# A change to a kernel

A Trainium2 kernel in Tile. Each change is traced through the code before it is run; then its result is given, and at the end why.

## The inputs

The reference program's inputs, by name, type and shape:

~~~text
x: float32 [8, 128, 512]
itok_B_2_6: int32 [8]
itok_B_3_7: int32 [8]
itok_Bx16_0_63: int32 [8, 16]
itok_B_207_1644: int32 [8]
itok_B_0_7: int32 [8]
L0_cond_W_gate: float32 [1376, 512]
L0_cond_W_up: float32 [1376, 512]
L0_cond_W_down: float32 [512, 1376]
L0_cond_A_gate: float32 [1, 16, 16, 512]
L0_cond_B_gate: float32 [1, 16, 1376, 16]
L0_cond_A_up: float32 [1, 16, 16, 512]
L0_cond_B_up: float32 [1, 16, 1376, 16]
L0_cond_A_down: float32 [1, 16, 16, 1376]
L0_cond_B_down: float32 [1, 16, 512, 16]
L0_ffn_base_W: float32 [512, 512]
L0_ffn_router_W: float32 [8, 512]
L0_ffn_lora_A: float32 [8, 512, 16]
L0_ffn_lora_B: float32 [8, 16, 512]
L1_cond_A: float32 [8, 512, 16]
L1_cond_B: float32 [8, 16, 512]
L1_ffn_A: float32 [8, 16, 512]
L1_ffn_B: float32 [8, 512, 16]
L1_ffn_Wr: float32 [8, 512]
L1_ffn_br: float32 [8]
L2_cond_Wq: float32 [4096, 512]
L2_cond_Wk: float32 [1024, 512]
L2_cond_Wv: float32 [1024, 512]
L2_cond_Wo: float32 [512, 4096]
L2_cond_q_norm_w: float32 [128]
L2_cond_k_norm_w: float32 [128]
L2_cond_k_cache: float32 [64, 32, 8, 128]
L2_cond_v_cache: float32 [64, 32, 8, 128]
L2_ffn_W: float32 [512, 512]
L2_ffn_b: float32 [512]
L2_ffn_A: float32 [512, 32]
L2_ffn_Bmat: float32 [32, 512]
L2_ffn_LiMEs: float32 [8, 32]
L3_cond_W: float32 [512, 512]
L3_cond_Wr: float32 [8, 512]
L3_cond_A: float32 [8, 16, 512]
L3_cond_B: float32 [8, 512, 16]
L3_ffn_A_w: float32 [512, 512]
L3_ffn_B_w: float32 [512, 512]
L3_ffn_Wq_w: float32 [16, 512]
L3_ffn_keys: float32 [64, 16]
~~~

## The kernel

This version passes the check below. Parts that the changes do not touch are left out, as marked.

~~~python
import itertools
import math
from contextlib import ExitStack
from types import SimpleNamespace
import concourse.bass as bass
import concourse.tile as tile
from concourse import bass_isa, mybir
from concourse._compat import with_exitstack
F32 = mybir.dt.float32
I32 = mybir.dt.int32
AF = mybir.ActivationFunctionType
ALU = mybir.AluOpType
AX = mybir.AxisListType
PSUM = bass.MemoryType.PSUM
P = 128
NB = 8
NT = NB * P
D = 512
DC = D // P
TG = NT // 512
FF = 1376
NF = (FF + P - 1) // P
HQ, HK, HD = 32, 8, 128
L = 512
LK = L + P
NQ = 8
GK = HK // NQ
REP = HQ // HK
# ... lines 29 to 40 left out
def forward(ctx: ExitStack, tc: tile.TileContext, a: dict, out: bass.AP):
    nc = tc.nc
    pe, act, dve, pool, sp = nc.tensor, nc.scalar, nc.vector, nc.gpsimd, nc.sync
    def mm(o, lhsT, rhs, start, stop):
        pe.matmul(o, lhsT, rhs, start=start, stop=stop)
    const = ctx.enter_context(tc.tile_pool(name="const", bufs=1))
# ... lines 47 to 52 left out
    rp = c1.enter_context(tc.tile_pool(name="rp", bufs=1, side="right"))
    x = xpool.tile([P, DC, NT], F32, tag="x", name="x")
    w3T, wB3T, A2T = (
        nc.dram_tensor(n, shape, F32, kind="Internal").ap()
        for n, shape in (("w3_turned", (D, D)), ("wB3_turned", (D, P)), ("A2_turned", (32, D)))
    )
    late_weights = [
        (a["base3"][d * P : (d + 1) * P, :], w3T[:, d * P : (d + 1) * P].rearrange("(b i) (q j) -> q i b j", i=32, j=32))
        for d in range(DC)
    ]
    late_weights.append((a["wB3"], wB3T.rearrange("(b i) (q j) -> q i b j", i=32, j=32)))
    late_weights.append((
        a["A2"].rearrange("(c p) r -> p c r", p=P), A2T.rearrange("i (c q j) -> q i c j", q=4, j=32)
# ... lines 66 to 73 stand in the diff
    cg = ExitStack()
    st = cg.enter_context(tc.tile_pool(name="st", bufs=2))
    def gate_weights(f, by=sp, parts=(slice(0, DC),)):
        fw = min(P, FF - f * P)
        fs = slice(f * P, f * P + fw)
        ws = [st.tile([P, DC, P], F32, tag="w" + n, name=f"w{n}_{f}") for n in "gu"]
        for cs in parts:
            for n, w in zip("gu", ws):
                by.dma_start(w[:, cs, :fw], a[f"W{n}T"].rearrange("(c p) o -> p c o", p=P)[:, cs, fs])
        return ws
    ids0_i = const.tile([P, NB], I32, tag="lora_ids_i", name="lora_ids_i")
    for c in range(DC):
        for t in (slice(0, 256), slice(256, 512)) if c == 0 else (slice(0, 512),):
            sp.dma_start(x[:, c, t], a["xT"][c * P : (c + 1) * P, t])
        if c == 0:
            first = gate_weights(0, act, (slice(0, 1), slice(1, 2), slice(2, DC)))
        if c == 1:
            sp.dma_start(ids0_i, a["lora_ids"].partition_broadcast(P))
    sp.dma_start(x[:, :, 512:NT], a["xT"].rearrange("(c p) t -> p c t", p=P)[:, :, 512:NT])
    second = gate_weights(1)
    eps = const.tile([P, 1], F32, tag="eps", name="eps")
    pool.memset(eps, EPS_RMS)
    nought = w0.tile([P, NT // 4], F32, tag="tdm", name="nought")
    dve.memset(nought, 0.0)
    ramp = w0.tile([P, P], F32, tag="ramp", name="ramp")
    p_div32 = const.tile([P, 1], F32, tag="p_div32", name="p_div32")
# ... lines 100 to 106 left out
    within32 = w0.tile([P, 32], F32, tag="within32", name="within32")
    dve.transpose(within32, ramp[:, 0:32])
    p_mod32 = within32[:, 0:1]
    def of_partition(name, l, scalar, op, r=None):
        t = const.tile([P, 1], F32, tag=name, name=name)
# ... lines 112 to 117 left out
    p_mod16 = of_partition("p_mod16", upper, -16.0, ALU.mult, p_mod32)
    p_div16 = of_partition("p_div16", p_div32, 2.0, ALU.mult, upper)
    part = of_partition("part", p_div32, 32.0, ALU.mult, p_mod32)
    ident = const.tile([P, P], F32, tag="ident", name="ident")
    block16 = const.tile([P, 8], F32, tag="block16", name="block16")
    dve.tensor_scalar(block16, eight, p_div16, None, ALU.is_equal)
    def ints(name, n, where=const):
        ti = where.tile([P, n], I32, tag=name + "_i", name=name + "_i")
# ... lines 126 to 130 left out
    def rows(name, n, where=const):
# ... lines 132 to 134 left out
    ids0 = const.tile([P, NB], F32, tag="lora_ids", name="lora_ids")
    dve.tensor_copy(ids0, ids0_i)
    sel8 = const.tile([P, 8], F32, tag="sel8", name="sel8")
    dve.tensor_tensor(sel8, ids0, block16, ALU.mult)
    row0 = const.tile([P, 1], F32, tag="row0", name="row0")
    dve.tensor_reduce(row0, sel8, AX.X, ALU.add)
    dve.tensor_scalar(row0, row0, 16.0, p_mod16, ALU.mult, ALU.add)
    row0_i = const.tile([P, 1], I32, tag="row0_i", name="row0_i")
    rows_known = dve.tensor_copy(row0_i, row0)
    dve.tensor_scalar(ident, ramp, part, None, ALU.is_equal)
    half16 = const.tile([P, 8], F32, tag="half16", name="half16")
    dve.tensor_scalar(half16, block16, 0.5, None, ALU.mult)
    block32 = const.tile([P, 4], F32, tag="block32", name="block32")
    dve.tensor_scalar(block32, eight[:, 0:4], p_div32, None, ALU.is_equal)
    lower = const.tile([P, 8, 8], F32, tag="lower", name="lower")
    dve.tensor_tensor(
        lower,
        eight.unsqueeze(1).to_broadcast([P, 8, 8]),
        eight.unsqueeze(2).to_broadcast([P, 8, 8]),
        ALU.is_lt,
    )
    ids1 = ints("adapter_ids", NB)
# ... lines 157 to 163 stand in the diff
    }
# ... lines 165 to 171 stand in the diff
            lang.unsqueeze(2).to_broadcast([P, NB, 8]),
            ALU.is_equal,
        )
        yield dve.tensor_scalar(bias3, bias3, 5.0, None, ALU.mult)
        for what, order in (("v", "p (b c j) -> p b c j"), ("k", "p (b j c) -> p b c j")):
            selp = w0.tile([P, NB, 4, 4], F32, tag="selp", name="selp_" + what)
            yield dve.tensor_tensor(
                selp,
                table.rearrange(order, b=NB, c=4),
                block32.unsqueeze(1).unsqueeze(1).to_broadcast([P, NB, 4, 4]),
                ALU.mult,
            )
            page = const.tile([P, NB * 4], F32, tag="page", name="page_" + what)
            yield dve.tensor_reduce(page.rearrange("p (b c) -> p b c", c=4), selp, AX.X, ALU.add)
            yield dve.tensor_scalar(page, page, 32.0, p_mod32, ALU.mult, ALU.add)
            for qd in range(NQ):
                yield dve.tensor_scalar(kvrow[what][:, qd, :], page, float(NQ), float(qd), ALU.mult, ALU.add)
    def load_small(dst_pool, name, shape, src, tag=None, bufs=None):
        kw = {} if bufs is None else {"bufs": bufs}
        t = dst_pool.tile(shape, F32, tag=tag or name, name=name, **kw)
        sp.dma_start(t, src)
        return t
# ... lines 194 to 217 stand in the diff
            if bias is not None:
                lb = sm.tile(n8, F32, tag="lg", name=f"lg_{tag}_{g}")
                dve.tensor_tensor(lb, lg, bias[:, g * HB : (g + 1) * HB, :], ALU.add)
                lg = lb
            mx = sm.tile([P, HB], F32, tag="mx", name=f"mx_{tag}_{g}")
            dve.tensor_reduce(mx, lg, AX.X, ALU.max)
            e = sm.tile(n8, F32, tag="e", name=f"e_{tag}_{g}")
            dve.tensor_tensor(e, lg, mx.unsqueeze(2).to_broadcast(n8), ALU.subtract)
            act.activation(e, e, AF.Exp)
            if topk:
                by = lg if topk == "logits" else e
                n88 = [P, HB, 8, 8]
                me = by.unsqueeze(3).to_broadcast(n88)
                other = by.unsqueeze(2).to_broadcast(n88)
# ... lines 232 to 234 left out
                dve.tensor_tensor(r2, other, me, ALU.is_equal)
                dve.tensor_tensor(r2, r2, lower.unsqueeze(1).to_broadcast(n88), ALU.mult)
                dve.tensor_tensor(r1, r1, r2, ALU.add)
                rank = sm.tile(n8, F32, tag="rank", name=f"rank_{tag}_{g}")
                dve.tensor_reduce(rank, r1, AX.X, ALU.add)
                dve.scalar_tensor_tensor(e, rank, 2.0, e, ALU.is_lt, ALU.mult)
            s = sm.tile([P, HB], F32, tag="s", name=f"s_{tag}_{g}")
            dve.tensor_reduce(s, e, AX.X, ALU.add)
            dve.tensor_scalar(s, s, 1.0 / mult, None, ALU.mult)
            dve.reciprocal(s, s)
            dve.tensor_tensor(e, e, s.unsqueeze(2).to_broadcast(n8), ALU.mult)
            mw = sm.tile([P, HB, P], F32, tag="mw", name=f"mw_{tag}_{g}", bufs=1)
            dve.tensor_tensor(
                mw.rearrange("p i (e r) -> p i e r", r=16),
                M[g][:, :, 0:128].rearrange("p i (e r) -> p i e r", r=16),
                e.unsqueeze(3).to_broadcast([P, HB, 8, 16]),
# ... lines 251 to 253 left out
        def mix(g, bank):
            pt = bank([P, HB, P], f"midTp_{tag}_{g}")
            for i in range(HB):
                pe.transpose(pt[:, i, :], E[g][:, i, :], ident)
            T[g] = sm.tile([P, 512], F32, tag="midT", name=f"midT_{tag}_{g}")
            act.copy(T[g], pt.rearrange("p i t -> p (i t)"))
        def outs(g, os, bank):
            tok = slice(g * 512, (g + 1) * 512)
            for o in os:
                ps = bank([P, 512], f"eo_{tag}_{g}_{o}")
                if base is not None:
                    for c in range(DC):
                        mm(ps, base[:, c, o * P : (o + 1) * P], yT[:, c, tok], c == 0, False)
                mm(ps, wB[:, o * P : (o + 1) * P], T[g], base is None, True)
                evac(o, tok, ps)
# ... lines 269 to 281 stand in the diff
    wB1 = load_small(ew, "wB1", [P, D], a["wB1"], tag="wB")
    br = rows("br", 8)
    base0 = load_small(wop, "base0", [P, DC, D], chunks(a["base0"]), tag="o7")
    with c0:
        psp = c0.enter_context(tc.tile_pool(name="psp", bufs=8, space=PSUM))
        def gathered(name, n):
            t = w0.tile([P, n], F32, tag=name, name=name)
            pool.indirect_dma_start(
                out=t, out_offset=None, in_=a[name],
                in_offset=bass.IndirectOffsetOnAxis(ap=row0_i[:, 0:1], axis=0),
            )
            return t
        idle = psp.tile([P, NT // 4], F32, tag="mm", name="idle")
        for _ in range(5):
            mm(idle, nought[:, 0:P], nought, True, True)
        Ag, Au = gathered("Ag", D), gathered("Au", D)
# ... lines 298 to 303 stand in the diff
                yield dve.transpose(spare[:, cols], Ad[:, cols])
                for q in range(4):
                    kept(sp.dma_start(
# ... lines 307 to 319 stand in the diff
            k = n // P
            r = w0.tile([P, (n + P - 1) // P, P], F32, tag=tag, name=name)
            kept(sp.dma_start(r[:, 0:k, :], src[0 : k * P].rearrange("(f p) r -> p f r", p=P)))
            if n % P:
                kept(sp.dma_start(r[: n - k * P, k, :], src[k * P : n]))
            return r
        def transposed(t, n, name, tag=None):
            k = (n + P - 1) // P
            r = w0.tile([P, k, P], F32, tag=tag or name, name=name)
            for q in range(0, k, 4):
                m = min(4, k - q)
                ps = psp.tile([P, 4, P], F32, tag="mm", name=f"{name}_{q}")
# ... lines 332 to 335 left out
                act.copy(r[:, q : q + len(full), :], ps[:, 0 : len(full), :])
                if len(full) < m:
                    w = n - (q + m - 1) * P
                    act.copy(r[:w, q + m - 1, :], ps[:w, m - 1, :])
            return r
        def quarter(j):
            return slice(j * NT // 4, (j + 1) * NT // 4)
        def slot(j):
            return slice(j * 32, (j + 1) * 32)
        def mmq(o, lhsT, rhs, start, stop):
            pe.matmul(o, lhsT, rhs, start=start, stop=stop, skip_group_check=True)
        def bank(name):
            return psp.tile([P, 2, NT // 4], F32, tag="mm", name=name)
        def pair_masked(dst, ps):
            dve.tensor_tensor(
                dst.rearrange("p (i t) -> p i t", i=2),
                ps.rearrange("p (i t) -> p i t", i=2),
                half2.unsqueeze(2).to_broadcast([P, 2, P]),
                ALU.mult,
            )
        half2 = w0.tile([P, 2], F32, tag="half2", name="half2")
        dve.tensor_reduce(half2, half16.rearrange("p (j i) -> p i j", i=2), AX.X, ALU.add)
        tgm = w0.tile([P, NT // 4], F32, tag="tgm", name="tgm")
        tum = w0.tile([P, NT // 4], F32, tag="tum", name="tum")
        def lora_in():
            AT = [transposed(t, D, n) for t, n in ((Ag, "AgT"), (Au, "AuT"))]
            ps = bank("t")
            for k in range(2):
                for c in range(DC):
                    for j in range(4):
                        mmq(ps[slot(j), k, :], AT[k][:, c, slot(j)], x[:, c, quarter(j)], k == 0 and c == 0, c == DC - 1)
            pair_masked(tgm, ps[:, 0, :])
            pair_masked(tum, ps[:, 1, :])
        h = w0.tile([P, NF, NT], F32, tag="h", name="h")
        def gates(f, ws, between):
            fw = min(P, FF - f * P)
# ... lines 372 to 382 left out
        xs = ypool.tile([P, TG, 4, 2, NT // 4], F32, tag="y", name="xs0")
        def token_blocks(g):
            return [x[:, 2 * i : 2 * i + 2, quarter(2 * g + j)] for i in range(2) for j in range(2)]
        def token_sums(g):
            b11, b12, b21, b22 = token_blocks(g)
            t1, t2, t3, t4 = (xs[:, g, k] for k in range(4))
            for o, l, r in ((t1, b12, b11), (t2, b22, t1), (t3, b22, b12), (t4, b21, t2)):
                kept(dve.tensor_tensor(o, l, r, ALU.subtract))
        def weight_sums(f, ws, by=pool):
            fw = min(P, FF - f * P)
# ... lines 393 to 401 left out
        def gates_by_seven(f, A, meanwhile):
            fw = min(P, FF - f * P)
            fs = slice(f * P, f * P + fw)
# ... lines 405 to 408 left out
            def new(name, g):
                return st.tile([P, NT // 4], F32, tag=f"{name}{g}", name=f"{name}_{f}_{g}", bufs=1)[:fw]
            B = []
            for g in range(TG):
                b11, _, b21, b22 = token_blocks(g)
                t1, t2, t3, t4 = (xs[:, g, k] for k in range(4))
# ... lines 415 to 417 left out
                kept(act.copy(p1, one[:, 0]))
                into(two[:, 0], s2, t2, True)
                into(two[:, 1], s1, t1, False)
# ... lines 421 to 432 left out
            for (W, t), at in (((Bg, tgm), ((0, 0), (1, 1))), ((Bu, tum), ((2, 0), (1, 0)))):
                for g in range(TG):
                    for i, (k, h_) in enumerate(at):
                        j = 2 * g + i
                        mmq(B[g][k][:, h_], W[slot(j), fs], t[slot(j), :], False, True)
            for g, (one, two, six, p1, u, _, _, _) in enumerate(B):
# ... lines 439 to 446 left out
        def lora_gates(f, banks):
            fw = min(P, FF - f * P)
            fs = slice(f * P, f * P + fw)
            for k, (B, t) in enumerate(((Bg, tgm), (Bu, tum))):
                for j in range(4):
                    mmq(banks[j][:fw, k, :], B[slot(j), fs], t[slot(j), :], False, True)
            for j in range(4):
                sg = st.tile([P, NT // 4], F32, tag=f"g{1 + j % 2}{j // 2}", name=f"sg_{f}_{j}", bufs=1)
                act.activation(sg[:fw], banks[j][:fw, 0, :], AF.Silu)
                dve.tensor_tensor(h[:fw, f, quarter(j)], sg[:fw], banks[j][:fw, 1, :], ALU.mult)
        NH = NF // 2
        LAST = FF - (NF - 1) * P
        wd, wl = [], []
        def down_loaded():
            for k in range(2):
                os_ = slice(2 * k * P, (2 * k + 2) * P)
                t = w0.tile([P, NF, 2 * P], F32, tag=f"wd{k}", name=f"wd_{k}")
                kept(sp.dma_start(
                    t[:, 0 : NF - 1, :],
                    a["WdT"][0 : (NF - 1) * P, os_].rearrange("(f p) o -> p f o", p=P),
                ))
                kept(sp.dma_start(t[:LAST, NF - 1, :], a["WdT"][(NF - 1) * P : FF, os_]))
                kept(sp.dma_start(t[LAST:, NF - 1, :], Bd[slot(0), os_]))
                wd.append(t)
        def last_loaded():
            wl.append([wd[k][:, NF - 1, :] for k in range(2)])
            both = w0.tile([P, 2, D], F32, tag="Bu", name="wl_12")
            ends = [w0.tile([P, 2 * P], F32, tag=t, name=f"wl_3_{t}") for t in ("tgm", "tum")]
            wl.extend([[both[:, i, 2 * k * P : (2 * k + 2) * P] for k in range(2)] for i in range(2)])
            wl.append(ends)
            for t, h_ in ((both[:, 0], slice(0, D)), (both[:, 1], slice(0, D)), (ends[0], slice(0, 2 * P)), (ends[1], slice(2 * P, D))):
                kept(sp.dma_start(t[:LAST], a["WdT"][(NF - 1) * P : FF, h_]))
            for q, t, h_ in ((1, both[:, 0], slice(0, D)), (2, both[:, 1], slice(0, D)), (3, ends[0], slice(0, 2 * P)), (3, ends[1], slice(2 * P, D))):
                kept(sp.dma_start(t[LAST:], Bd[slot(q), h_]))
# ... lines 481 to 492 left out
        def h_sums(g, t, held=lambda: None):
# ... lines 494 to 496 left out
            t1, t2, t4 = (t[:, n] for n in range(3))
            for o, l, r in ((t1, b12, b11), (t2, b22, t1), (t4, b21, t2)):
                kept(dve.tensor_tensor(o, l, r, ALU.subtract))
            held((b11, b21, b22, t1, t2, b12, t4))
            kept(dve.tensor_tensor(b12, b22, b12, ALU.subtract))
        kept = tc.keep_in_program_order
        with tc.issue_after(rows_known.ins):
            for g in range(TG):
                token_sums(g)
            A = weight_sums(1, second, dve)
        banks = gates(0, first, lora_in)
        lora_gates(0, banks)
        rot, angles, turn_angles = rotary(tc, rp, w0, lens, part, rows, kept)
        tabled = tables()
        turning = turned_by_parts(h)
# ... lines 512 to 519 stand in the diff
                down_loaded()
            if f == NF // 2:
                AW = [down_weights(0, wop.tile([P, 3, NH, P], F32, tag="os", name="wds_0"))]
        cg.close()
        st = c0.enter_context(tc.tile_pool(name="st2", bufs=2, reuse_waits="tile"))
        ranks_turned.append(loaded(down_turned, FF, "AdT", "Bg"))
        last_loaded()
        w11 = const.tile([P, 136], F32, tag="w11", name="w11")
        def weights_turned():
            for n in range(0, len(late_weights), 2):
                ts = []
                for i, (src, _) in enumerate(late_weights[n : n + 2]):
                    t = w0.tile([P, 2, D], F32, tag=("Ad", "Bg")[i], name=f"late_{n + i}")
# ... lines 533 to 536 left out
                for (_, dst), (t, m) in zip(late_weights[n : n + 2], ts):
                    kept(dve.transpose(t[:, 1, :m], t[:, 0, :m]))
                    for q in range(4):
                        kept(sp.dma_start(dst[q], t[32 * q : 32 * q + 32, 1, :m].rearrange("i (b j) -> i b j", j=32)))
                yield
        def ranks_to_ranks(wb1T):
            ps = psp.tile([P, 136], F32, tag="mm", name="w11p")
            for c in range(DC):
                mm(ps, wb1T[:, c, :], wmr1[:, c, :], c == 0, c == DC - 1)
            act.copy(w11, ps)
        tdm = w0.tile([P, NT // 4], F32, tag="tdm", name="tdm")
        def lora_down(AdT):
            ps = bank("td")
            for f in range(NF):
                fw = min(P, FF - f * P)
                for j in range(4):
                    mmq(ps[slot(j), 0, :], AdT[:fw, f, slot(j)], h[:fw, f, quarter(j)], f == 0, f == NF - 1)
            pair_masked(tdm, ps[:, 0, :])
            for j in range(4):
                act.copy(h[LAST:, NF - 1, quarter(j)], tdm[slot(j), :])
        class Down:
            def __init__(self, g, k):
                self.g, self.k = g, k
                self.even, self.odd = (bank(f"dn_{g}_{k}_{j}") for j in range(2))
                self.p1, self.u = (
                    st.tile([P, NT // 4], F32, tag=n, name=f"{n}_dn_{g}_{k}") for n in ("dp", "du")
# ... lines 563 to 568 left out
            def begin(self):
                a11, b11 = AW[self.k][0], HB_[self.g][0]
                self.into(self.even[:, 0], a11, b11, True)
                kept(act.copy(self.p1, self.even[:, 0]))
            def go_on(self):
                a11, a12, a22, s1, s2, s3, s4 = AW[self.k]
                b11, b21, b22, t1, t2, t3, t4 = HB_[self.g]
                u, p1, even, odd = self.u, self.p1, self.even, self.odd
                self.into(odd[:, 1], s1, t1, True)
# ... lines 578 to 585 left out
                for (i, j), ps in self.c.items():
                    q = 2 * self.g + j
                    mmq(ps, wl[q][self.k][:, i * P : (i + 1) * P], h[:, NF - 1, quarter(q)], False, True)
            def out(self):
                for (i, j), ps in self.c.items():
                    y = y0[:, 2 * self.k + i, quarter(2 * self.g + j)]
                    if (i, j) == (0, 0):
                        act.copy(y, ps)
# ... lines 594 to 596 left out
            return psp.tile(shape, F32, tag="mm", name=name)
        HB_ = []
# ... lines 599 to 606 left out
        h_sums(0, ypool.tile([P, 3, NH, NT // 4], F32, tag="y", name="hs_0"), meanwhile)
        turning = weights_turned()
        downs[0].go_on()
        next(turning)
        downs[1].go_on()
        h_sums(1, st.tile([P, 3, NH, NT // 4], F32, tag="hs", name="hs_1", bufs=1), HB_.append)
        y0 = ypool.tile([P, DC, NT], F32, tag="y", name="y0")
# ... lines 614 to 619 left out
        next(turning)
        mids0, route0, mix0, outs0 = experts("l0", wmr0, "probs", 2.0, None, wB0, base0, y0, add_to_x)[:4]
# ... lines 622 to 625 left out
        next(turning)
# ... lines 627 to 629 left out
    psa = ExitStack()
    with psa:
        c2 = psa.enter_context(ExitStack())
        ps_ = psa.enter_context(tc.tile_pool(name="psa", bufs=2, space=PSUM, reuse_waits="tile"))
        sums = nc.dram_tensor("sums", (HQ * NB // REP, REP * P), F32, kind="Internal").ap()
        def small_bank(shape, name):
            return ps_.tile(shape, F32, tag="av", name=name)
# ... lines 637 to 655 stand in the diff
        mids0(1, small_bank)
# ... lines 657 to 673 stand in the diff
        c1.close()
        cl = ExitStack()
        late = cl.enter_context(tc.tile_pool(name="late", bufs=1, side="right"))
        def bank(tag, shape, name):
            return ps_.tile(shape, F32, tag=tag, name=name, bufs=2 if tag == "av" else 3)
        def room(tag, shape, name):
            return (ypool if tag == "y" else wop).tile(shape, F32, tag=tag, name=name)
        def end_of(in_order):
            return ending(
                tc, a, out, x, ident, bias3, experts, late,
                lambda shape, name: ww.tile(shape, F32, tag="q7", name=name),
                lambda shape, name: ww.tile(shape, F32, tag="qs", name=name), room, chunks, mm, late_turned, in_order,
            )
        y2, end = att.run(late, end_of, bank, lambda: sp.dma_start(kept, x))
        c2.close()
        c3 = ExitStack()
        w3 = c3.enter_context(tc.tile_pool(name="w3", bufs=1, reuse_waits="tile"))
        ex["sm"] = c3.enter_context(tc.tile_pool(name="sm3", bufs=2, side="right", reuse_waits="tile"))
        end.open3(w3, ex["sm"])
        end.layer2(y2, bank, do=range(NB - 2, NB))
    redo_i = const.tile([P, 1], I32, tag="redo_i", name="redo_i")
    def sums_checked(behind):
        odd, all_ = (w3.tile([P, HQ * NB], F32, tag=t, name=t) for t in ("odd", "all"))
        sp.dma_start(all_, sums.rearrange("n (a c) -> (n a) c", c=HQ * NB))
# ... lines 698 to 700 left out
        some = const.tile([P, 1], F32, tag="some", name="some")
        dve.tensor_reduce(some, odd, AX.X, ALU.max)
        anyone = const.tile([P, 1], F32, tag="anyone", name="anyone")
# ... lines 704 to 708 left out
        end.layer3(lambda tag, shape, name: psp.tile(shape, F32, tag="mm", name=name), sums_checked)
    cl.close()
    redo = nc.values_load(redo_i[0:1, 0:1], min_val=0, max_val=1)
    with tc.If(redo > 0):
        sp.dma_start(x, kept)
        y2 = attention_any(tc, a, x, ident, lens, kvrow, part, ww, wop, ypool, eps, rows, chunks, mm)
        with ExitStack() as c3:
            late = c3.enter_context(tc.tile_pool(name="late_a", bufs=1, side="right"))
            w3 = c3.enter_context(tc.tile_pool(name="w3_a", bufs=1))
            ex["sm"] = c3.enter_context(tc.tile_pool(name="sm3_a", bufs=2, side="right"))
            psp = c3.enter_context(tc.tile_pool(name="ps3_a", bufs=8, space=PSUM))
            def bank(tag, shape, name):
                return psp.tile(shape, F32, tag="mm", name=name)
            end = ending(
                tc, a, out, x, ident, bias3, experts, late,
                lambda shape, name: ww.tile(shape, F32, tag="q7", name=name),
                lambda shape, name: ww.tile(shape, F32, tag="qs", name=name), room, chunks, mm, late_turned,
# ... lines 726 to 734 left out
def attention(tc, a, x, ident, lens, kvrow, part, ww, wop, ypool, sums, rot, eps, psa, c2, chunks, mm):
    nc = tc.nc
    pe, act, dve, pool, sp = nc.tensor, nc.scalar, nc.vector, nc.gpsimd, nc.sync
    NC = LK // P
    NP = NB // 2
# ... lines 740 to 744 left out
    hide = ap.tile([P, NB, 4], F32, tag="hide", name="hide")
    dve.tensor_tensor(
        hide,
        kpos.unsqueeze(1).to_broadcast([P, NB, 4]),
        lens.unsqueeze(2).to_broadcast([P, NB, 4]),
# ... lines 750 to 753 left out
    for m in ("k", "q"):
        ws = ap.tile([P, NB, HD], F32, tag="ts" + m, name="ts" + m)
        wx = ap.tile([P, NB, HD], F32, tag="tx" + m, name="tx" + m)
        for dst, w, tr in ((ws, straight[m], "cos"), (wx, crossed[m], "sin")):
            for i in range(2):
                h = slice(i * 64, (i + 1) * 64)
                pool.tensor_tensor(
                    dst[:, :, h], w[:, h].unsqueeze(1).to_broadcast([P, NB, 64]), trig[tr], ALU.mult
# ... lines 762 to 769 left out
    wk = c2.enter_context(tc.tile_pool(name="wk", bufs=2))
# ... lines 771 to 773 left out
    S = {n: {} for n in range(len(steps))}
    turned, turned_new = (
        nc.dram_tensor("turned_" + name, (len(steps), 4, 32, 4, m, 32), F32, kind="Internal").ap()
# ... lines 777 to 780 left out
    def kept(i):
        return tc.keep_in_program_order(i) if running or i.ins.engine == pool.engine else i
    def pair(n):
        p = steps[n][1]
        return slice(2 * p, 2 * p + 2)
    HW = REP * HD // 2
    def blocks(dst_pool, tag, name, n):
# ... lines 788 to 790 left out
        t1, t2, t3, t4 = (sums_[:, k] for k in range(4))
        def factors():
            for o, l, r in ((t1, b12, b11), (t2, b22, t1), (t3, b22, b12), (t4, b21, t2)):
                kept(dve.tensor_tensor(o, l, r, ALU.subtract))
                yield
        return SimpleNamespace(raw=raw, factors=factors, B=(b11, b21, b22, t1, t2, t3, t4))
    KW = HD + HW
    def weights(qd):
        W[qd] = w = blocks(ww, "q", f"q7_{qd}", KW)
        at = 0
        for m, width in (("Wk", HD), ("Wq", REP * HD), ("Wv", HD)):
# ... lines 802 to 810 left out
        for _ in ops:
            pass
    def gather(n, what):
        qd, p = steps[n]
        t = []
        for j in range(2):
# ... lines 817 to 820 left out
            for c in range(4):
                i = (2 * p + j) * 4 + c
                kept(pool.indirect_dma_start(
                    out=d[:, c, :], out_offset=None, in_=kc if what == "k" else vc,
                    in_offset=bass.IndirectOffsetOnAxis(ap=kvrow[what][:, qd, i : i + 1], axis=0),
# ... lines 826 to 828 left out
    def combine(t, a11, a12, a21, a22):
        s1, s2, s3, s4 = (t[:, k] for k in range(4))
        def ops():
# ... lines 832 to 848 left out
                late.append(late[0].tile([P, NP, 4, 2, P], F32, tag="yT", name="xs_all"))
# ... lines 850 to 856 left out
    def seven(A, B, name, u, two, out2, out4, c11, c12, c21, c22, at):
        a11, a12, a22, s1, s2, s3, s4 = A
        b11, b21, b22, t1, t2, t3, t4 = B
# ... lines 860 to 868 left out
        one = psa.tile([P, n], F32, tag="mm", name=f"{name}_one", bufs=3)
        p6, p5, fresh = two()
        six = psa.tile([P, n], F32, tag="mm", name=f"{name}_six", bufs=3)
# ... lines 872 to 896 left out
    def project(n, at={}):
# ... lines 898 to 912 left out
        S[n].update(q=q, k=k, ssq=wk.tile([P, 2, REP + 1], F32, tag="ssq", name=f"ssq_{n}"))
        def two():
            p6 = psa.tile([P, KW], F32, tag="st", name=f"q_six_{n}", bufs=3)
            return p6, psa.tile([P, KW], F32, tag="mm", name=f"q_five_{n}", bufs=3), True
# ... lines 917 to 934 left out
    def rotate(n):
        both = wk.tile([P, 2, REP + 1, HD], F32, tag="r", name=f"r_{n}", bufs=1)
# ... lines 937 to 984 left out
    def written(dst, t, by=(sp,)):
# ... lines 986 to 1067 left out
    def mix(n, j):
        v, pT = vals[n % 2 * 2 + j], S[n]["pT", j]
        S[n]["av", j] = ps = psa.tile([P, REP * P], F32, tag="av", name=f"av_{n}_{j}")
        for c in range(NC):
            kept(pe.matmul(
                ps, v[:, c, :], pT[:, c, :, :].rearrange("p i t -> p (i t)"), start=c == 0, stop=c == NC - 1,
                skip_group_check=True,
# ... lines 1075 to 1088 left out
    def leave(n, at={}):
# ... lines 1090 to 1104 left out
            t = psa.tile([P, 2, HW], F32, tag="mm", name=f"wo_two_{n}", bufs=3)
# ... lines 1106 to 1111 left out
    def scratch(shape, name):
        return wk.tile(shape, F32, tag="pT", name=name)
# ... lines 1114 to 1166 left out
        def some(ops, k=1):
# ... lines 1168 to 1289 left out
def attention_any(tc, a, x, ident, lens, kvrow, part, ww, wop, ypool, eps, rows, chunks, mm):
    nc = tc.nc
    pe, act, dve, pool, sp = nc.tensor, nc.scalar, nc.vector, nc.gpsimd, nc.sync
    y2 = ypool.tile([P, NB, D], F32, tag="y", name="y2a")
    with ExitStack() as c2:
        rp = c2.enter_context(tc.tile_pool(name="rp", bufs=1))
        psa = c2.enter_context(tc.tile_pool(name="psa", bufs=2, space=PSUM))
        with tc.tile_pool(name="ra", bufs=1) as tp:
# ... lines 1298 to 1302 left out
        with tc.tile_pool(name="kpos_i", bufs=1) as tp:
# ... lines 1304 to 1308 left out
        wk = c2.enter_context(tc.tile_pool(name="wk", bufs=2))
# ... lines 1310 to 1358 left out
        def project(qd, b):
            wkv, wq = W[qd]
            kn, vn = gather(qd, b)
            tok = slice(b * P, (b + 1) * P)
# ... lines 1363 to 1376 left out
            mask = wk.tile([P, LK], F32, tag="mask", name=f"mask_{id_}")
# ... lines 1378 to 1383 left out
            ps = psa.tile([P, 512], F32, tag="mm", name=f"kv_{id_}")
# ... lines 1385 to 1391 left out
                ps = psa.tile([P, 512], F32, tag="mm", name=f"q_{id_}_{g}")
# ... lines 1393 to 1416 left out
            ps = psa.tile([P, GK, P], F32, tag="mm", name=f"kTn_{id_}")
# ... lines 1418 to 1422 left out
                ps = psa.tile([P, 512], F32, tag="mm", name=f"kTc_{id_}_{g}")
# ... lines 1424 to 1426 left out
                ps = psa.tile([P, 512], F32, tag="mm", name=f"qTp_{id_}_{g}")
# ... lines 1428 to 1458 left out
            ps = psa.tile([P, 512], F32, tag="mm", name=f"av_{id_}")
# ... lines 1460 to 1465 left out
            ps = psa.tile([P, 512], F32, tag="mm", name=f"wo_{id_}")
# ... lines 1467 to 1509 left out
def ending(
    tc, a, out, x, ident, bias3, experts, early, tile_of_w2, tile_of_aw, room, chunks, mm, late_turned, kept=lambda i: i
):
    nc = tc.nc
    pe, act, dve, pool, sp = nc.tensor, nc.scalar, nc.vector, nc.gpsimd, nc.sync
    NE, NR = 64, 8
    NA = NT // 2 // P
    HB = NB // TG
    WR = 136 + NE
    def half(g):
        return slice(g * 512, (g + 1) * 512)
    def slot(j):
        return slice(j * 32, (j + 1) * 32)
# ... lines 1523 to 1545 left out
        for _ in range(3):
            yield
        ps = bank("mm", [P, DC, 8], "alp")
# ... lines 1549 to 1560 left out
            Y2T.append(early.tile([P, DC, NT], F32, tag="yT", name="y2T"))
        ps = bank("mm", [P, DC, P], f"y2T_{b}")
# ... lines 1563 to 1567 left out
            Y2T.append(early.tile([P, DC, NT], F32, tag="yT", name="y2T"))
# ... lines 1569 to 1584 left out
        ps = bank("mm", [P, NT // 4], "z2")
# ... lines 1586 to 1590 left out
        ps = bank("mm", [P, P], "hdT")
# ... lines 1592 to 1599 left out
        ps = bank("mm", [P, NA, 32], "hd")
# ... lines 1601 to 1606 left out
    def product(q, tags, bank, at=range(2), begun=False, part=slice(None)):
# ... lines 1608 to 1694 left out
    def open3(w3, ex_sm):
# ... lines 1696 to 1712 left out
        L3.wmr = w3.tile([P, DC, WR], F32, tag="wmr3", name="wmr3")
# ... lines 1714 to 1717 left out
    def copied(shape, name, ps, dst=None):
# ... lines 1719 to 1722 left out
        ps = bank("mm", [P, D], "qwp")
# ... lines 1724 to 1726 left out
        ps = bank("mm", [P, P], "qbp")
# ... lines 1728 to 1731 left out
        ps = bank("mm", [P, DC, NE], "fkp")
# ... lines 1733 to 1735 left out
        ps = bank("mm", [P, NE], "gkp")
# ... lines 1737 to 1746 left out
    def right_sums(b11, b12, b21, b22, t):
        t1, t2, t3, t4 = (t[:, k] for k in range(4))
# ... lines 1749 to 1755 left out
    class Seven:
        def __init__(self, name, bank, A, B, apart=False):
# ... lines 1758 to 1777 left out
        def lead(self):
            a11, a12, a22, s1, s2, s3, s4 = self.A
            b11, b21, b22, t1, t2, t3, t4 = self.B
# ... lines 1781 to 1787 left out
        def close(self):
            a11, a12, a22, s1, s2, s3, s4 = self.A
            b11, b21, b22, t1, t2, t3, t4 = self.B
# ... lines 1791 to 1795 left out
    S = {}
# ... lines 1797 to 1817 left out
        ps = bank("mm", [P, D], "gp")
# ... lines 1819 to 1822 left out
    def scores(g, bank):
        M, T = L3.steps[4:]
        w3 = L3.w3
        n64 = [P, HB, NE]
        ps = bank("mm", n64, f"sc3_{g}")
# ... lines 1828 to 1855 left out
    def ranks(g, bank):
        T = L3.steps[5]
# ... lines 1858 to 1879 left out
    def turned(g, bank):
        for i in range(HB):
            b = g * HB + i
# ... lines 1883 to 1885 left out
            act.copy(L3.zgT[:, :, b * P : (b + 1) * P], ps)
# ... lines 1887 to 1895 left out
    def summed_up(g, k):
        f = S["o", g, k]
        for (i, j), (ps, more) in reversed(f.c.items()):
            o = 2 * k + i
            tok = slice(g * 512 + j * 256, g * 512 + (j + 1) * 256)
            t = x[:, o, tok]
            if more is not None:
                dve.tensor_tensor(t, t, more, ALU.add)
    def last_out(g, k):
        f = S["o", g, k]
        for ij in ((1, 1), (0, 1), (0, 0), (1, 0)):
            o = 2 * k + ij[0]
            n = P if f.apart and ij == (1, 0) else 2 * P
            for h in range(0, 2 * P, n):
                by = act if g and (ij == (0, 1) or h) else sp
                ps = f.c[ij][0][:, h : h + n]
                tok = slice(g * 512 + ij[1] * 256 + h, g * 512 + ij[1] * 256 + h + n)
                t = x[:, o, tok]
                dve.tensor_tensor(t, ps, t, ALU.add)
                by.dma_start(out[o * P : (o + 1) * P, tok], t)
    def layer2(y2, bank, do=range(NB)):
        begun = (0, 0) in H
        if begun:
            product(0, ("st", "st"), bank, part=slice(12, 15))
        for b in do:
            turn(y2, b, bank)
        if begun:
            product(0, ("st", "st"), bank, part=slice(15, 16))
# ... lines 1924 to 1944 left out
    def layer3(bank, between=lambda behind: None):
# ... lines 1946 to 1976 left out
        both = [S["o", 1, k] for k in range(2)]
        for k, f in enumerate(both):
            f.lead()
            summed_up(1, k)
        for k, f in enumerate(both):
# ... lines 1982 to 1987 left out
def arrays_of(i):
# ... lines 1989 to 1991 left out
    h["xT"] = i["x"].reshape(NT, D).T
# ... lines 1993 to 1995 left out
    ):
        h[name] = i[key].reshape(-1)
    h["WgT"], h["WuT"], h["WdT"] = i["L0_cond_W_gate"].T, i["L0_cond_W_up"].T, i["L0_cond_W_down"].T
    h["Ag"] = i["L0_cond_A_gate"].reshape(256, D)
    h["Au"] = i["L0_cond_A_up"].reshape(256, D)
    h["Ad"] = i["L0_cond_A_down"].reshape(256, FF)
    h["Bg"] = i["L0_cond_B_gate"][0].transpose(0, 2, 1).reshape(256, FF)
    h["Bu"] = i["L0_cond_B_up"][0].transpose(0, 2, 1).reshape(256, FF)
    h["Bd"] = i["L0_cond_B_down"][0].transpose(0, 2, 1).reshape(256, D)
    def mid_and_router(A, router):
        return np.concatenate([A, router.T], axis=1)
# ... lines 2007 to 2013 stand in the diff
    h["br"] = i["L1_ffn_br"]
    h["WqT"], h["WkT"], h["WvT"], h["WoT"] = (i[f"L2_cond_W{n}"].T for n in "qkvo")
    h["q_norm"], h["k_norm"] = i["L2_cond_q_norm_w"], i["L2_cond_k_norm_w"]
    h["k_cache"], h["v_cache"] = i["L2_cond_k_cache"], i["L2_cond_v_cache"]
    h["inv_freq"] = (1.0 / 10000.0 ** (np.arange(0, HD, 2) / HD)).astype(np.float32)
    h["W2T"] = i["L2_ffn_W"].T
    h["A2"], h["Bmat"] = i["L2_ffn_A"], i["L2_ffn_Bmat"]
    h["Li"], h["LiT"] = i["L2_ffn_LiMEs"], i["L2_ffn_LiMEs"].T
    h["b2c"] = i["L2_ffn_b"].reshape(DC, P).T
    h["b8"] = i["L2_ffn_b"][0:8]
    h["wmr3"] = mid_and_router(i["L3_cond_A"].reshape(128, D).T, i["L3_cond_Wr"])
    h["wB3"] = i["L3_cond_B"].transpose(0, 2, 1).reshape(128, D)
    h["base3"] = i["L3_cond_W"].T
    h["AwT"], h["BwT"] = i["L3_ffn_A_w"].T, i["L3_ffn_B_w"].T
    h["Wq3"], h["keysT"] = i["L3_ffn_Wq_w"].T, i["L3_ffn_keys"].T
    return {k: np.ascontiguousarray(v) for k, v in h.items()}
def kernel(**inputs):
# ... lines 2031 to 2035 left out
    for name, v in arrays_of(inputs).items():
        arrays[f"in_{name}"] = v
        a[name] = nc.dram_tensor(f"in_{name}", v.shape, mybir.dt.from_np(v.dtype), kind="ExternalInput").ap()
    out = nc.dram_tensor("out_0", (D, NT), F32, kind="ExternalOutput").ap()
# ... lines 2040 to 2042 left out
    return np.ascontiguousarray(r.results[0]["out_0"].T).reshape(NB, P, D)
~~~

## The check

Each version is built for the chip and then run in the instruction-level simulator with its race detector on. The run must end, and the outputs must be finite and agree with the reference within bounds. A version can fail by a data race, a semaphore race, a deadlock, NaN or inf, wrong values, a read of memory that it has not written, or a refusal by the build. The simulator fills memory that was never written with NaN and refuses most reads of bytes that still belong to an earlier tile. Tile gives a tile its slot at its first write; tiles of one tag take their slots in the order in which the code first writes them, while other ready work may be reordered; a deadlock over slots is found when the kernel is built. The race detector takes semaphore waits and drains, with what follows from them, as order. Queue order serves between TensorE's matmuls and transposes, except in the row-tile case below; on another engine it does not order a compute instruction's write after an earlier compute instruction's read, whatever the distance. It also counts as data races, when nothing orders them, two engines on one PSUM bank and 32-partition quadrant, reads included; two matmuls from different row tiles of one tiling mode into one bank and quadrant; and two Pool instructions in which different Q7 cores both read or both write the same 16 partitions, the cores being counted from each operand's start partition. A wait on an engine's compute instruction covers its earlier compute instructions. Most reads of SBUF or PSUM bytes last written under another tensor's name are refused, padding included.

## Change 1, to the kernel above

~~~diff
--- before.py
+++ after.py
@@ -66,8 +66,9 @@
     ))
     y2_turned = nc.dram_tensor("y2_turned", (NB - 2, 32, 4 * DC, 4, 32), F32, kind="Internal").ap()
     late_turned = w3T, wB3T, A2T, y2_turned
-    down_turned, adapter_turned = (
-        nc.dram_tensor(n, (rows_, P), F32, kind="Internal").ap() for n, rows_ in (("AdT", FF), ("wb1T", D))
+    down_turned, adapter_turned, first_turned = (
+        nc.dram_tensor(n, (rows_, P), F32, kind="Internal").ap()
+        for n, rows_ in (("AdT", FF), ("wb1T", D), ("wa1T", D))
     )
     c0 = ExitStack()
     w0 = c0.enter_context(tc.tile_pool(name="w0", bufs=1))
@@ -157,7 +158,9 @@
     lens = ints("seqlens", NB)
     lang = ints("lang_ids", NB)
     table = ints("block_table", NB * 16, w0)
-    mask1 = const.tile([P, NB], F32, tag="mask1", name="mask1")
+    own2 = const.tile([P, 2], F32, tag="own2", name="own2")
+    row1 = const.tile([P, 1], F32, tag="row1", name="row1")
+    row1_i = const.tile([P, 1], I32, tag="row1_i", name="row1_i")
     bias3 = const.tile([P, NB, 8], F32, tag="bias3", name="bias3")
     kvrow = {
         what: const.tile([P, NQ, NB * 4], I32, tag="kvrow_" + what, name="kvrow_" + what) for what in "vk"
@@ -165,7 +168,15 @@
     def tables():
         for tf, ti in to_float:
             yield dve.tensor_copy(tf, ti)
-        yield dve.tensor_scalar(mask1, ids1, p_div16, None, ALU.is_equal)
+        of_slot = w0.tile([P, NB], F32, tag="of_slot", name="of_slot")
+        yield dve.tensor_tensor(
+            of_slot.rearrange("p (s i) -> p s i", i=2), ids1.rearrange("p (i s) -> p s i", i=2),
+            block16.rearrange("p (s i) -> p s i", i=2), ALU.mult,
+        )
+        yield dve.tensor_reduce(row1, of_slot, AX.X, ALU.add)
+        yield dve.tensor_scalar(row1, row1, 16.0, p_mod16, ALU.mult, ALU.add)
+        yield dve.tensor_copy(row1_i, row1)
+        yield dve.tensor_reduce(own2, block16.rearrange("p (s i) -> p i s", i=2), AX.X, ALU.add)
         yield dve.tensor_tensor(
             bias3,
             eight.unsqueeze(1).to_broadcast([P, NB, 8]),
@@ -194,24 +205,26 @@
     def chunks(ap):
         return ap.rearrange("(c p) o -> p c o", p=P)
     HB = NB // TG
-    def experts(tag, wmr, topk, mult, bias, wB, base, yT, evac, mid_of=None, width=136):
+    def experts(tag, wmr, topk, mult, bias, wB, base, yT, evac, mid_into=None, width=136):
         M, E, T = {}, {}, {}
         sm = ex["sm"]
-        def operands(tok):
-            if mid_of:
-                return mid_of(tok)
-            return [(yT[:, c, tok], wmr[:, c, :]) for c in range(DC)]
         def mids(g, bank):
             m = sm.tile([P, HB, width], F32, tag="mid", name=f"mid_{tag}_{g}")
+            M[g] = m
+            if mid_into:
+                each = [bank[j % 2]([P, width], f"midp_{tag}_{g}_{j}") for j in range(HB)]
+                for j, ps in enumerate(each):
+                    mid_into(ps, g, j)
+                for j, ps in enumerate(each):
+                    act.copy(m[:, j, :], ps)
+                return
             for j in range(HB // 2):
                 ps = bank([P, 2, width], f"midp_{tag}_{g}_{j}")
                 for i in range(2):
                     t0 = (g * HB + 2 * j + i) * P
-                    ops = operands(slice(t0, t0 + P))
-                    for k, (l, r) in enumerate(ops):
-                        mm(ps[:, i, :], l, r, k == 0, k == len(ops) - 1)
+                    for c in range(DC):
+                        mm(ps[:, i, :], yT[:, c, t0 : t0 + P], wmr[:, c, :], c == 0, c == DC - 1)
                 act.copy(m[:, 2 * j : 2 * j + 2, :], ps)
-            M[g] = m
         def route(g):
             n8 = [P, HB, 8]
             lg = M[g][:, :, 128:136]
@@ -269,13 +282,6 @@
         return mids, route, mix, outs, M, T
     def add_to_x(o, tok, ps):
         dve.tensor_tensor(x[:, o, tok], ps, x[:, o, tok], ALU.add)
-    def block_masked(dst, ps, mask, g):
-        return dve.tensor_tensor(
-            dst.rearrange("p (b t) -> p b t", t=P),
-            ps.rearrange("p (b t) -> p b t", t=P),
-            mask[:, 4 * g : 4 * g + 4].unsqueeze(2).to_broadcast([P, 4, P]),
-            ALU.mult,
-        )
     wmr0 = load_small(ew, "wmr0", [P, DC, 136], chunks(a["wmr0"]), tag="wmr")
     wB0 = load_small(ew, "wB0", [P, D], a["wB0"], tag="wB")
     wmr1 = load_small(ew, "wmr1", [P, DC, 136], chunks(a["wmr1"]), tag="wmr")
@@ -298,6 +304,11 @@
         Bg, Bu = gathered("Bg", FF), gathered("Bu", FF)
         Ad, Bd = gathered("Ad", FF), gathered("Bd", D)
         def turned_by_parts(h):
+            for f, name in ((NF - 4, "wa1"), (NF - 3, "wb1")):
+                kept(pool.indirect_dma_start(
+                    out=h[:, f, 0:D], out_offset=None, in_=a[name],
+                    in_offset=bass.IndirectOffsetOnAxis(ap=row1_i[:, 0:1], axis=0),
+                ))
             spare = h[:, NF - 2 : NF, :].rearrange("p f t -> p (f t)")
             half = 672
             for cols in (slice(0, half), slice(half, FF)):
@@ -307,13 +318,13 @@
                         down_turned[cols].rearrange("(b i) (q j) -> q i b j", i=32, j=32)[q],
                         spare[32 * q : 32 * q + 32, cols].rearrange("i (b j) -> i b j", j=32),
                     ))
-            kept(sp.dma_start(h[:, NF - 3, 0:D], a["wb1"]))
-            yield dve.transpose(h[:, NF - 3, D : 2 * D], h[:, NF - 3, 0:D])
-            for q in range(4):
-                kept(sp.dma_start(
-                    adapter_turned.rearrange("(b i) (q j) -> q i b j", i=32, j=32)[q],
-                    h[32 * q : 32 * q + 32, NF - 3, D : 2 * D].rearrange("i (b j) -> i b j", j=32),
-                ))
+            for f, home in ((NF - 4, first_turned), (NF - 3, adapter_turned)):
+                yield dve.transpose(h[:, f, D : 2 * D], h[:, f, 0:D])
+                for q in range(4):
+                    kept(sp.dma_start(
+                        home.rearrange("(b i) (q j) -> q i b j", i=32, j=32)[q],
+                        h[32 * q : 32 * q + 32, f, D : 2 * D].rearrange("i (b j) -> i b j", j=32),
+                    ))
             ranks_turned.append(loaded(adapter_turned, D, "wb1T", "AgT"))
         ranks_turned = []
         def loaded(src, n, name, tag):
@@ -512,8 +523,8 @@
         for f in range(1, NF):
             after = f + 1 < NF and weight_sums(f + 1, gate_weights(f + 1))
             gates_by_seven(f, A, itertools.chain(
-                itertools.islice(tabled, 15) if f < 3 else itertools.islice(angles, 3),
-                itertools.islice(turning, 3 <= f < 7),
+                itertools.islice(tabled, 17) if f < 3 else itertools.islice(angles, 3),
+                itertools.islice(turning, 3 <= f < 8),
             ))
             A = after
             if f == 2:
@@ -637,19 +648,24 @@
         def large_bank(shape, name):
             return ps_.tile(shape, F32, tag="st", name=name, bufs=3)
         att = attention(tc, a, x, ident, lens, kvrow, part, ww, wop, ypool, sums, rot, eps, ps_, c2, chunks, mm)
-        l1 = att.scratch([P, DC * P + NT], "l1")
+        l1 = att.scratch([P, DC * P + TG * P], "l1")
         wa1 = l1[:, 0 : DC * P].rearrange("p (c r) -> p c r", c=DC)
-        sp.dma_start(wa1, chunks(a["wa1"]))
-        t1 = l1[:, DC * P : DC * P + NT]
+        sp.dma_start(wa1, chunks(first_turned))
+        t1 = l1[:, DC * P :].rearrange("p (g t) -> p g t", g=TG)
+        def slot(j):
+            return slice(32 * j, 32 * j + 32)
+        def in_slot(o, lhsT, rhs, start, stop):
+            pe.matmul(o, lhsT, rhs, start=start, stop=stop, skip_group_check=True)
         def adapt(g):
-            tok = slice(g * 512, (g + 1) * 512)
-            ps = small_bank([P, 512], f"t1_{g}")
+            ps = small_bank([P, P], f"t1_{g}")
             for c in range(DC):
-                mm(ps, wa1[:, c, :], x[:, c, tok], c == 0, c == DC - 1)
-            return block_masked(t1[:, tok], ps, mask1, g)
+                for j in range(HB):
+                    b = g * HB + j
+                    in_slot(ps[slot(j), :], wa1[:, c, slot(j)], x[:, c, b * P : (b + 1) * P], c == 0, c == DC - 1)
+            return dve.tensor_scalar(t1[:, g, :], ps, own2[:, g : g + 1], None, ALU.mult)
         mids1, route1, mix1, outs1 = experts(
             "l1", None, None, 16.0, br.unsqueeze(1).to_broadcast([P, NB, 8]), wB1, None, None, add_to_x,
-            mid_of=lambda tok: [(t1[:, tok], w11)],
+            mid_into=lambda o, g, j: in_slot(o, t1[slot(j), g, :], w11[slot(j), :], True, True),
         )[:4]
         mix0(0, large_bank)
         outs0(0, (0, 1), large_bank)
@@ -657,17 +673,20 @@
         route0(1)
         outs0(0, (2, 3), large_bank)
         mix0(1, small_bank)
-        outs0(1, (0, 1), large_bank)
+        outs0(1, (0,), large_bank)
         adapted = adapt(0)
-        outs0(1, (2, 3), large_bank)
-        mids1(0, small_bank)
+        outs0(1, (1,), large_bank)
+        mids1(0, (small_bank, large_bank))
         route1(0)
+        outs0(1, (2,), large_bank)
         att.begin()
         att.begun(adapted)
+        mix1(0, small_bank)
+        outs0(1, (3,), large_bank)
+        outs1(0, (0, 1, 2), large_bank)
         adapt(1)
-        mix1(0, small_bank)
-        outs1(0, range(DC), large_bank)
-        mids1(1, small_bank)
+        outs1(0, (3,), large_bank)
+        mids1(1, (small_bank, large_bank))
         route1(1)
         att.first(lambda: mix1(1, small_bank), lambda *o: outs1(1, o, large_bank))
         kept = nc.dram_tensor("kept_x", (P, DC, NT), F32, kind="Internal").ap()
@@ -2007,7 +2026,7 @@
     h["wmr0"] = mid_and_router(i["L0_ffn_lora_A"].transpose(1, 0, 2).reshape(D, 128), i["L0_ffn_router_W"])
     h["wB0"] = i["L0_ffn_lora_B"].reshape(128, D)
     h["base0"] = i["L0_ffn_base_W"].T
-    h["wa1"] = i["L1_cond_B"].reshape(128, D).T
+    h["wa1"] = i["L1_cond_B"].reshape(128, D)
     h["wb1"] = i["L1_cond_A"].transpose(0, 2, 1).reshape(128, D)
     h["wmr1"] = mid_and_router(i["L1_ffn_A"].reshape(128, D).T, i["L1_ffn_Wr"])
     h["wB1"] = i["L1_ffn_B"].transpose(0, 2, 1).reshape(128, D)
~~~

### Trace

1. Hunks in order.
   - DRAM: `first_turned` (512×128) joins `adapter_turned`.
   - `mask1` goes; `own2`, `row1`, `row1_i` come in `const`.
   - `tables()` makes `of_slot` in `w0`, then `row1`, `row1_i`, `own2`.
   - `experts` swaps `mid_of` for `mid_into`, using four PSUM tiles taken from two bank functions.
   - `block_masked` goes.
   - `turned_by_parts` gathers `wa1` and `wb1` into `h[:, NF-4]` and `h[:, NF-3]`, and transposes both.
   - The `islice` limits become 17 and 8.
   - `l1` shrinks; `adapt` uses 32-column slots; layer-1 calls move among the `outs0` calls.
   - The host stores `wa1` unturned.

2. Row selection. `block16[p, n]` is 1 where n equals `p_div16`. In `ids1.rearrange("p (i s) -> p s i", i=2)`, place (s, i) holds id number 4i+s. In `block16` place (s, i) is n = 2s+i. For p = 40, `p_div16` = 2, so s=1, i=0, which is block 1. For p = 56, `p_div16` = 3, so s=1, i=1, which is block 5. For p = 127, s=3, i=1, which is block 7. The sum over eight places leaves one id, and `row1` = 16·id + `p_mod16`, at most 127. `wa1` and `wb1` both have 128 rows, so the gather stays in bounds. The largest value is exact in fp32 and in the int copy.

3. Mask. `own2` reduces `"p (s i) -> p i s"`, shape [P,2,4], over s, giving 1 at column i = `p_div16` mod 2. Partitions 32j..32j+15 belong to g=0 and the next 16 to g=1. That agrees with step 2, where i stands for g and s for j.

4. Does `tables()` end in two trips? The `ints` calls printed after `to_float` starts give ids1, lens, lang and table, so 4. The new block yields 5, `bias3` 2, and the two kvrow rounds 2·(3+8)=22. The sum is 33, against 2·17=34. The old figures were 29 against 30. How `gates_by_seven` drains `meanwhile` is left out. `row1_i` is yield 8, inside f=1, ahead of the first `turning` at f=3.

5. Does `turning` finish before the `h` rows are overwritten? NF=11, so the rows are 7 and 8, with `spare` in 9 and 10.
   - f=3: the two gathers, then the first Ad transpose.
   - f=4: its stores, then the second Ad transpose.
   - f=5: stores, then transpose of row 7.
   - f=6: four stores from row 7, then transpose of row 8.
   - f=7: four stores from row 8, then `loaded(adapter_turned ...)`.

   There are four yields and five resumptions (`3 <= f < 8`), so the tail is reached. Row 7 receives its real gate values only at f=7, after its stores appear in program order at f=6. Row 8 gets them at f=8. The tracked write-after-read covers both rows. Nothing wraps round: the row-7 stores wait on the transpose, that on the gather, and that on `row1_i`, none of which needs row 7's gate output.

6. Are the gathered bytes complete before the transpose? `out=h[:, f, 0:D]` fills 512 columns on 128 partitions, and the transpose reads exactly `h[:, f, 0:D]`. The out half D:2D is wholly written before its stores read it. An indirect DMA belongs on the GpSimd queue by the Trainium skill's DMA page, and `pool` issues it. `row1_i` is written by VectorE, a dependency between queues that the framework tracks.

7. Transposed layout. A 32×32 block transpose gives out[32q+i, 32b+j] = in[32q+j, 32b+i]. The store sends it to row 32b+i, column 32q+j, which is the full transpose. `first_turned` is (512,128), so `chunks` gives [128,4,128], the shape of `wa1`. All 128 columns are covered by q=0..3. `w11` comes from `wb1T` built of gathered rows, so its row p has the same adapter and rank as `wa1` column p.

8. `adapt(0)`. For each c, j=0..3 write `ps[slot(j), :]` from `wa1[:, c, slot(j)]` [128,32] and `x` block j [128,128]. The four outputs share one bank in four quadrants. Does `start` at c=0 for j=1 clear j=0's sum? The PSUM page gives the zero region as the bank times the quadrants written, so each slot clears only its own. Every matmul contracts over 128 rows, so no differing row tiles meet. At c=3 the sums close, and the DVE multiply reads [P,128] from PSUM with the SBUF scalar `own2[:, g : g + 1]`, one tensor input, legal.

9. `mids1(0)`. The operands are `t1[slot(j), 0, :]` [32,128] and `w11[slot(j), :]` [32,136], starting at 0, 32, 64 and 96, which are legal row positions. This is the sharp place: four row tiles run at once, and two in one bank would race. Each j has its own tile, padded to a bank: j=0 and 2 in "av", j=1 and 3 in "st". "av" has 2 slots and "st" 3, so all four can be live before the first `act.copy`. No slot must be freed by a later copy, so there is no slot deadlock. Each output is 544 bytes and stays in a bank.

10. Can a later row tile hit a bank while an earlier one still writes it? A reused slot waits for its former reader's release, and that reader waited for the matmul. In `mids1(1)` the j=0 tile is first written after `mix1(0)` and `adapt(1)` used "av". The order comes from waits. The result for block 4g+j contracts 32 rows, of which `own2` left the 16 of group g, and the other 16 are zeros times finite numbers. The value equals the old masked product.

11. Order on `x`. `adapt(0)` follows `outs0(0, (0, 1))` and `outs0(0, (2, 3))`. `outs0(1, ...)` now runs for 0, 1, 2 and 3, and the last stands before `adapt(1)`, so group 1 is read complete. `outs1(0, ...)` comes after `adapt(0)` and covers 0,1,2 then 3, each output once.

12. SBUF slots of `sm`. "midT" has two: l0_0, l0_1, l1_0. `mix1(0)` needs l0_0, whose last reader `outs0(0, (2, 3))` is earlier in the code. l0_1 is still read by `outs0(1, (3,))`, and remains in the other slot. "mw" has one slot: `route1(0)` follows `mix0(1)`, and `route1(1)` follows `mix1(0)`. "mid" rotates likewise.

13. `y0` and `base0` now live past `att.begin()`, since `outs0(1, (3,))` comes after it. Could something in `begin` need their slots and hold up that call? Its body is left out. The printed attention `kept` holds order only when `running` or on Pool, and `outs0` uses PE and DVE matmuls and adds without `kept`, so the printed lines show no circle. This remains the least visible risk.

14. Names and space. `slot` is redefined with the same value in one scope. `w11` and `own2` are written before use. `adapted` is still a DVE instruction. The `l1` tile falls from 1536 to 768 floats, and `t1` views the last 256 as [P,2,128]. Additions to `const` and `w0` are a few dozen bytes. No printed line still uses `mask1`, `block_masked` or `mid_of`.

15. Weighing. No fault was found in indices, zero regions, row tiles or lifetimes. The riskiest access is the four row-tile matmuls of `mids1`, closed by `bank[j % 2]` giving each its own PSUM tile. A slot cycle through the unseen `att.begin`, or an uncounted table yield, would be the likeliest miss. The forecast is a pass.

Verdict before the run: it passes the check (chance of passing: 82 in 100).

### Result

The version passed the check.

## Why change 1 passed

A near version failed with a data race:

~~~text
PsumBankConflict: PSUM bank conflict (core 0): PE WRITE(midp_l1_0_0_1822) and the earlier PE WRITE(midp_l1_0_0_1822) both use PSUM bank 3, partitions 0-31, and nothing orders them: the earlier instruction is PE instruction #736 and engine PE is only synchronized with PE instructions through #730. PSUM collision: two Tensor Engine matmuls from different row tiles (stationary operands at SBUF partitions 0 and 32, tiling mode 32x128) write the same PSUM bank quadrant (partitions 0-127 and 0-127) without ordering. The PE array runs different row tiles of one tiling mode concurrently; on trn2 this is NRT error 1004 (PSUM_COLLISION) at 4 or more fp32 columns per matmul and silently wrong sums at 1 [cut]
~~~

From that version to this one:

~~~diff
--- before.py
+++ after.py
@@ -213,10 +213,9 @@
             M[g] = m
             if mid_into:
-                both = [bank([P, 2, width], f"midp_{tag}_{g}_{j}") for j in range(HB // 2)]
-                for i in range(2):
-                    for j, ps in enumerate(both):
-                        mid_into(ps[:, i, :], g, 2 * j + i)
-                for j, ps in enumerate(both):
-                    act.copy(m[:, 2 * j : 2 * j + 2, :], ps)
+                each = [bank[j % 2]([P, width], f"midp_{tag}_{g}_{j}") for j in range(HB)]
+                for j, ps in enumerate(each):
+                    mid_into(ps, g, j)
+                for j, ps in enumerate(each):
+                    act.copy(m[:, j, :], ps)
                 return
             for j in range(HB // 2):
@@ -678,5 +677,5 @@
         adapted = adapt(0)
         outs0(1, (1,), large_bank)
-        mids1(0, small_bank)
+        mids1(0, (small_bank, large_bank))
         route1(0)
         outs0(1, (2,), large_bank)
@@ -688,5 +687,5 @@
         adapt(1)
         outs1(0, (3,), large_bank)
-        mids1(1, small_bank)
+        mids1(1, (small_bank, large_bank))
         route1(1)
         att.first(lambda: mix1(1, small_bank), lambda *o: outs1(1, o, large_bank))
~~~

The riskiest place is `mids1`. Its matmuls contract `t1[slot(j), g, :]` with `w11[slot(j), :]`, so their stationary operands start at partitions 0, 32, 64 and 96. These are four row tiles. The PSUM and TensorE pages of the Trainium skill let such tiles run concurrently, but different row tiles must not write one bank and quadrant unordered. The check grants queue order on TensorE except across row tiles.

The near version packed two blocks into each `bank([P, 2, width], ...)`. Its calls `mid_into(ps[:, i, :], g, 2 * j + i)` put `slot(0)` and `slot(1)` into `midp_l1_0_0`. The message names that tile, bank 3 and stationary partitions 0 and 32. Disjoint columns did not help. The pair is likely i=0 and i=1 of j=0; `slot(2)` and `slot(3)` in the second tile have the same shape.

Here `each = [bank[j % 2]([P, width], ...) for j in range(HB)]` gives each row tile its own PSUM tile. "av" supplies two of its 2 slots and "st" two of its 3, so all four fit before the first `act.copy`. A reused slot waits for its reader, which waited for its matmul.

`adapt` may share one bank. Its matmuls contract all 128 partitions, and the slots divide only the output quadrants, so each `start` clears only its own.

The trace in hindsight. The forecast was right. Step 9 decided it: four row tiles, four PSUM tiles, 2 of 2 "av" slots and 2 of 3 "st" slots, 544 bytes each. The near run confirms that step's claim that "two in one bank would race".

Recounted, the figures are 4+5+2+22 = 33 yields against 34, `row1_i` at yield 8, four yields in `turning` against five resumptions, and `l1` from 1536 to 768 floats.

Step 12's "midT" slot count rests on the left-out first `sm` pool. Step 13 rests on the left-out body of `att.begin`, and step 4 on how `meanwhile` is drained. The pass settles the slot-cycle and yield doubts for this build; timing on a chip was not run.

To carry over. When a contraction is cut into 32-partition slots, list each matmul's stationary start partition and its output bank. Unordered matmuls from different row tiles of one tiling mode need separate banks or quadrants even at disjoint columns, and for all of those tiles to be live at once the pool needs enough slots.
